# A change to a kernel

A Trainium2 kernel in raw Bass. Each change is traced through the code before it is run; then its result is given, and at the end why.

## The inputs

From the reference program:

~~~python
kernel_name = 'mk_adj_preln_d1_adj_r2_d87f23'
_drawn_inputs = setup_inputs
def setup_inputs(seed: int=0):
    np.random.seed(seed)
    _w = jnp.asarray
    def _rec_inputs():
        import jax
        import jax.numpy as jnp
        _gk = jax.random.key(seed)
        x = -0.0002928 + 1 * jax.random.normal(jax.random.fold_in(_gk, 1), (4096, 512), jnp.float32)
        _a = jax.random.bernoulli(jax.random.fold_in(_gk, 2), 0.000976562, (4096, 4096))
        _a = jnp.logical_or(_a, jnp.swapaxes(_a, -1, -2))
        _a = jnp.logical_or(_a, jnp.eye(4096, dtype=bool))
        _af = _a.astype(jnp.float32)
        adj = _af
        return (x, adj)
    x, adj = _rec_inputs()
    def _L0_gnn_setup():
        import jax, jax.numpy as jnp
        import numpy as np
        import math
        SENT_DIM = 512
        N_SENT = 2048
        key = jax.random.key(seed)
        ks = jax.random.split(key, 8)
        D = SENT_DIM
        s = 1.0 / math.sqrt(D)
        return {'sent_embed': jax.random.normal(ks[0], (N_SENT, D), dtype=jnp.float32), 'adj_tensor': jax.random.randint(ks[1], (N_SENT, N_SENT), 0, 2).astype(jnp.float32), 'W_q': jax.random.uniform(ks[2], (D, D), jnp.float32, -s, s), 'b_q': jax.random.uniform(ks[3], (D,), jnp.float32, -s, s), 'W_k': jax.random.uniform(ks[4], (D, D), jnp.float32, -s, s), 'b_k': jax.random.uniform(ks[5], (D,), jnp.float32, -s, s), 'W_v': jax.random.uniform(ks[6], (D, D), jnp.float32, -s, s), 'b_v': jax.random.uniform(ks[7], (D,), jnp.float32, -s, s)}
    _L0_gnn_all = _L0_gnn_setup()
    _L0_gnn_in = {k: v for k, v in _L0_gnn_all.items() if k in ('W_q', 'b_q', 'W_k', 'b_k', 'W_v', 'b_v')}
    del _L0_gnn_all
    return {'x': x, 'adj': adj, 'L0_gnn_W_q': _L0_gnn_in['W_q'], 'L0_gnn_b_q': _L0_gnn_in['b_q'], 'L0_gnn_W_k': _L0_gnn_in['W_k'], 'L0_gnn_b_k': _L0_gnn_in['b_k'], 'L0_gnn_W_v': _L0_gnn_in['W_v'], 'L0_gnn_b_v': _L0_gnn_in['b_v']}
def setup_inputs(seed=0):
    import zlib
    import numpy as np
    out = dict(_drawn_inputs(seed))
    spreads = {}
    factors = {'L0_gnn_W_q': 5.579,
     'L0_gnn_b_q': 8.0,
     'L0_gnn_W_k': 5.623,
     'L0_gnn_b_k': 8.0,
     'L0_gnn_b_v': 3.31}
    for name, (base, spread) in spreads.items():
        noise = np.random.default_rng([zlib.crc32(name.encode()), seed]).standard_normal(out[name].shape)
        drawn = base * np.exp(spread * noise) if base else spread * noise
        out[name] = jnp.asarray(drawn.astype(out[name].dtype))
    for name, factor in factors.items():
        out[name] = (out[name] * factor).astype(out[name].dtype)
    return out
~~~

## The kernel

This version passes the check below. Parts that the changes do not touch are left out, as marked.

~~~python
from contextlib import ExitStack
import concourse.bass as bass
from concourse import mybir
F32 = mybir.dt.float32
F16 = mybir.dt.float16
I32 = mybir.dt.int32
ALU = mybir.AluOpType
ACT = mybir.ActivationFunctionType
AX_X = mybir.AxisListType.X
ABSMAX = bass.bass_isa.ReduceOp.absmax
P = 128
NODES = 4096
DIM = 512
KC = DIM // P
TILES = NODES // P
CHUNK = 512
CHUNKS = NODES // CHUNK
BLOCKS = CHUNK // P
QUARTERS = 4
GROUP = 4
GROUPS = TILES // GROUP
EPS = 1e-5
SCALE = 1.0 / DIM ** 0.5
MASKED = -10000.0
# ... lines 25 to 29 left out
def adj_preln_attention(nc, x, adj, wq, bq, wk, bk, wv, bv, out):
    ctx = ExitStack()
    with ctx:
        def sb(name, shape, dt):
            return ctx.enter_context(nc.sbuf_tensor(name, shape, dt))
# ... lines 35 to 40 left out
        rows = sb("rows", [P, TILES, DIM], F32)
        v_pair = rows[:, :, :].bitcast(F16)
        ring = [sb(f"ring{u}", [P, NODES], F32) for u in range(2)]
        m_hi = sb("m_hi", [P, KC, DIM], F16)
        m_lo = sb("m_lo", [P, KC, DIM], F16)
# ... lines 46 to 51 left out
        t_rows = sb("t_rows", [P, DIM], F32)
        u_all = sb("u_all", [P, DIM], F32)
        x_again = [sb(f"x_again{u}", [P, DIM], F32) for u in range(2)]
        o_rows = [sb(f"o_rows{u}", [P, DIM], F32) for u in range(2)]
        ident = sb("ident", [P, P], F32)
        s_all = sb("s_all", [P, TILES], F32)
        s_tile = [sb(f"s_tile{u}", [P, 1], F32) for u in range(2)]
# ... lines 59 to 69 stand in the diff
        gain = sb("gain", [P, 1], F32)
        neg_gain = sb("neg_gain", [P, 1], F32)
        gain_inv = sb("gain_inv", [P, 1], F32)
        masked_at = sb("masked_at", [P, 1], F32)
        out_gain = sb("out_gain", [P, 1], F32)
# ... lines 75 to 118 stand in the diff
        stored = [sem("stored_a"), sem("stored_b")]
        class At:
            def __init__(self, half, u):
                self.half, self.u, self.n = half, u, half * 2 + u
            def back(self, k=1):
                d = self.u - k
# ... lines 125 to 130 stand in the diff
                eng.wait_ge(s, value)
        def wide(ap3, n):
            if known(n):
# ... lines 134 to 139 left out
        def tile_of(ap3, n, a, b):
            if known(n):
                return ap3[:, n, a:b]
            return ap3[:, bass.ds(n, 1), a:b].rearrange("p o d -> p (o d)")
        block = ctx.enter_context(nc.Block())
        @block.sync
        def _(sp):
            sp.dma_start(wv_sb, wv.rearrange("(k p) n -> p k n", p=P)).then_inc(S["wv_loaded"], 16)
            sp.dma_start(bv_all[:, :], bv.rearrange("(o n) -> o n", o=1).partition_broadcast(P)
                         .rearrange("p o n -> p (o n)")).then_inc(S["bv_loaded"], 16)
            for j, b in enumerate((bq, bk)):
                sp.dma_start(b_cols[:, j, :], b.rearrange("(k p) -> p k", p=P),
                             allow_slow_non_contiguous=True).then_inc(S["bias_loaded"], 16)
            sp.dma_start(wq_sb, wq.rearrange("(k p) n -> p k n", p=P)).then_inc(S["wqk_loaded"], 16)
# ... lines 154 to 174 stand in the diff
                row, row_back, row_next = start(at.n - 2), start(at.n - 1), start(at.n + 1)
                for q in range(QUARTERS):
                    if has_next:
                        if prev:
                            after(sp, "p_ready", CHUNKS * at.back().n + 2 * q + 2)
# ... lines 180 to 192 stand in the diff
            step(At(1, 1))
            with sp.Fori(2, TILES // 2 - 1) as i:
                step(At(i, 0))
                step(At(i, 1))
            last = TILES // 2 - 1
# ... lines 198 to 201 left out
            for u in range(2):
                sp.wait_ge(stored[u], 16 * (TILES // 2))
        @block.gpsimd
        def _(pool):
            nc.gpsimd.memset(ident[:, :], 0.0).then_inc(S["ident_zero"], 1)
            nc.gpsimd.memset(zeros[:, :], 0.0).then_inc(S["zeros_ready"], 1)
            pool.wait_ge(S["ident_zero"], 1)
            nc.gpsimd.affine_select(out=ident[:, :], in_=ident[:, :], compare_op=ALU.not_equal, fill=1.0,
                                    base=0, pattern=[[-1, P]], channel_multiplier=1
                                    ).then_inc(S["ident_ready"], 1)
            for k in range(2):
# ... lines 213 to 234 stand in the diff
            pe.wait_ge(S["wv_loaded"], 16)
            for k in range(KC):
                for e in range(KC):
# ... lines 238 to 284 stand in the diff
                                       start=(k == 0 and j == 0), stop=(k == KC - 1 and j == 2))
                mm.then_inc(S["t_ready"], 1)
            def transpose_t(at):
                after(pe, "t_copied", at.n + 1)
                after(pe, "tT_lo_ready", at.n)
                for k in range(KC):
                    mm = pe.transpose(tT_bank[:, k, :], t_rows[:, k * P:(k + 1) * P], ident[:, :])
                mm.then_inc(S["tT_ready"], 1)
            def scores(at, c):
# ... lines 294 to 297 left out
                for k in range(KC):
                    for j, (a, b) in enumerate(((tT_hi, hT_hi), (tT_hi, hT_lo), (tT_lo, hT_hi))):
                        mm = pe.matmul(z_bank[c % 2][:, :], a[at.u][:, k, :], b[:, k, span],
                                       start=(k == 0 and j == 0), stop=(k == KC - 1 and j == 2))
                mm.then_inc(S["z_ready"], 1)
            def transpose_p(at, c):
                after(pe, "p_ready", CHUNKS * at.n + c + 1)
                after(pe, "pT_lo_ready", CHUNKS * at.n + c - 1)
                for b in range(BLOCKS):
                    mm = pe.transpose(pT_bank[c % 2][:, b, :], probs[c % 2][:, b * P:(b + 1) * P], ident[:, :])
# ... lines 308 to 314 stand in the diff
                    for s, (a, off) in enumerate(((pT_hi, 0), (pT_hi, DIM), (pT_lo, 0))):
                        mm = pe.matmul(o_bank[at.u][:, :], a[c % 2][:, b, :], v_pair[:, j, off:off + DIM],
                                       start=(c == 0 and b == 0 and s == 0),
                                       stop=(c == CHUNKS - 1 and b == BLOCKS - 1 and s == 2))
                mm.then_inc(S["pv_done"], 1)
            def step(at, own=True, prev=True, older=True, fold=True):
                for c in range(CHUNKS):
                    if own:
                        scores(at, c)
                    if prev:
                        transpose_p(at.back(), c)
                    if c == 0 and older:
                        weigh_v(at.back(2), CHUNKS - 1)
                    if c > 0 and prev:
                        weigh_v(at.back(), c - 1)
                    if c == 2 and fold:
# ... lines 331 to 342 stand in the diff
            with pe.Fori(1, TILES // 2 - 1) as i:
                step(At(i, 0))
                step(At(i, 1))
            last = TILES // 2 - 1
            step(At(last, 0))
            step(At(last, 1), fold=False)
            step(At(last + 1, 0), own=False, fold=False)
            weigh_v(At(last, 1), CHUNKS - 1)
        @block.scalar
# ... lines 352 to 388 stand in the diff
            def exp(at, c):
                if c == 0:
                    after(act, "max_ready", at.n + 1)
                after(act, "pT_ready", CHUNKS * at.n + c - 1)
                nc.scalar.activation(probs[c % 2][:, :], ring[at.u][:, c * CHUNK:(c + 1) * CHUNK], ACT.Exp,
                                     bias=neg_max[at.u][:, 0:1], scale=gain[:, 0:1],
                                     accum_out=sums[at.u][:, c:c + 1]).then_inc(S["p_ready"], 1)
            def high_p(at, c):
                after(act, "pT_ready", CHUNKS * at.n + c + 1)
# ... lines 398 to 433 stand in the diff
            seq = [0]
            def link(ins):
                seq[0] += 1
                ins.then_inc(S["scale_seq"], 1)
                dve.wait_ge(S["scale_seq"], seq[0])
            def flat(ap3):
                return ap3.rearrange("p k n -> p (k n)")
            def magnitude(k):
                after(dve, "mag_reduced", k + 1)
                link(v.tensor_reduce(top[k][:, :], mag_all[k][:, :], AX_X, ALU.max))
                link(v.tensor_scalar(top[k][:, :], top[k][:, :], TINY, None, ALU.max))
                link(v.tensor_scalar(up_inv[k][:, :].bitcast(I32), top[k][:, :].bitcast(I32), EXPONENT, None,
                                     ALU.bitwise_and))
# ... lines 447 to 452 stand in the diff
                for k in range(KC):
# ... lines 454 to 572 stand in the diff
                after(dve, "tT_hi_ready", at.n + 1)
                v.tensor_tensor(tT_lo[at.u][:, :, :], tT_bank[:, :, :], tT_hi[at.u][:, :, :], ALU.subtract
                                ).then_inc(S["tT_lo_ready"], 1)
            def mask(at, c):
# ... lines 577 to 583 left out
                v.scalar_tensor_tensor(out=part, in0=z_bank[c % 2][:, :], scalar=s_tile[at.u][:, 0:1], in1=part,
                                       op0=ALU.add, op1=ALU.mult).then_inc(S["scored"], 1)
# ... lines 586 to 596 left out
            def finish_max(at):
                after(dve, "masked", CHUNKS * at.n + CHUNKS)
                v.tensor_scalar(neg_max[at.u][:, :], run_max[at.u][:, CHUNKS - 1:CHUNKS], neg_gain[:, 0:1], None,
                                ALU.mult).then_inc(S["max_ready"], 1)
# ... lines 601 to 605 left out
            def row_gain(at):
                after(dve, "p_ready", CHUNKS * at.n + CHUNKS)
                v.tensor_reduce(row_sum[:, :], sums[at.u][:, :], AX_X, ALU.add).then_inc(S["sum_ready"], 1)
                after(dve, "sum_ready", at.n + 1)
                v.reciprocal(row_inv[:, :], row_sum[:, :]).then_inc(S["inv_ready"], 1)
# ... lines 611 to 641 stand in the diff
    import concourse.bacc as _bacc
    from concourse import mybir as _mybir
# ... lines 644 to 654 left out
~~~

## The check

Each version is built for the chip and then run in the instruction-level simulator with its race detector on. The run must end, and the outputs must be finite and agree with the reference within bounds. A version can fail by a data race, a semaphore race, a deadlock, NaN or inf, wrong values, a read of memory that it has not written, or a refusal by the build. The simulator fills memory that was never written with NaN and refuses most reads of bytes that still belong to an earlier tile. The race detector takes semaphore waits and drains, with what follows from them, as order. Queue order serves between TensorE's matmuls and transposes, except in the row-tile case below; on another engine it does not order a compute instruction's write after an earlier compute instruction's read, whatever the distance. It also counts as data races, when nothing orders them, two engines on one PSUM bank and 32-partition quadrant, reads included; two matmuls from different row tiles of one tiling mode into one bank and quadrant; and two Pool instructions in which different Q7 cores both read or both write the same 16 partitions, the cores being counted from each operand's start partition. A wait on an engine's compute instruction covers its earlier compute instructions. Most reads of SBUF or PSUM bytes last written under another tensor's name are refused, padding included.

## Change 1, to the kernel above

~~~diff
--- before.py
+++ after.py
@@ -59,11 +59,14 @@
         run_max = [sb(f"run_max{u}", [P, CHUNKS], F32) for u in range(2)]
         neg_max = [sb(f"neg_max{u}", [P, 1], F32) for u in range(2)]
         sums = [sb(f"sums{u}", [P, CHUNKS], F32) for u in range(2)]
+        bv_all = sb("bv_all", [P, DIM], F32)
         row_sum = sb("row_sum", [P, 1], F32)
         row_inv = sb("row_inv", [P, 1], F32)
         row_out = [sb(f"row_out{u}", [P, 1], F32) for u in range(2)]
-        mag = [sb(f"mag{k}", [P, 4], F32) for k in range(2)]
-        mag_all = [sb(f"mag_all{k}", [P, 4], F32) for k in range(2)]
+        mag_v = sb("mag_v", [P, KC], F32)
+        mag_m = sb("mag_m", [P, KC + 1], F32)
+        mag = [mag_v, mag_m]
+        mag_all = [sb("mag_all_v", [P, KC], F32), sb("mag_all_m", [P, KC + 1], F32)]
         top = [sb(f"top{k}", [P, 1], F32) for k in range(2)]
         up = [sb(f"up{k}", [P, 1], F32) for k in range(2)]
         up_inv = [sb(f"up_inv{k}", [P, 1], F32) for k in range(2)]
@@ -75,44 +78,47 @@
         bq_bk = sb("bq_bk", [P, 1], F32)
         b_cols = sb("b_cols", [P, 2, KC], F32)
         zeros = sb("zeros", [P, P], F32)
-        stats = sb("stats", [P, GROUP, 6], F32)
+        stats = sb("stats", [P, 6], F32)
         mean_var = sb("mean_var", [P, GROUP, 2], F32)
-        var_eps = sb("var_eps", [P, GROUP], F32)
-        std = sb("std", [P, GROUP], F32)
-        rstd = sb("rstd", [P, GROUP], F32)
+        mean = sb("mean", [P, TILES], F32)
+        var_eps = sb("var_eps", [P, TILES], F32)
+        root = sb("root", [P, TILES], F32)
+        rstd = sb("rstd", [P, TILES], F32)
         newton = sb("newton", [P, GROUP], F32)
-        wq_sb = ring[1][:, 0:KC * DIM].rearrange("p (k n) -> p k n", k=KC)
-        wk_sb = ring[1][:, KC * DIM:2 * KC * DIM].rearrange("p (k n) -> p k n", k=KC)
-        m_f32 = ring[0][:, 0:KC * DIM].rearrange("p (k n) -> p k n", k=KC)
-        wv_sb = ring[0][:, KC * DIM:2 * KC * DIM].rearrange("p (k n) -> p k n", k=KC)
-        wvT_hi = sb("wvT_hi", [P, KC, DIM], F16)
+        half = KC * DIM
+        wv_sb = ring[0][:, 0:half].rearrange("p (k n) -> p k n", k=KC)
+        wk_sb = ring[0][:, half:2 * half].rearrange("p (k n) -> p k n", k=KC)
+        wq_sb = ring[1][:, 0:half].rearrange("p (k n) -> p k n", k=KC)
+        wvT = ring[1][:, half:2 * half].bitcast(F16).rearrange("p (s k n) -> p s k n", s=2, k=KC)
+        wvT_hi, wvT_lo = wvT[:, 0], wvT[:, 1]
+        m_f32 = rows[:, TILES - GROUP:TILES, :]
         w_all = penalty[0]
         dot_waste = penalty[1]
-        bv_all = t_rows
-        b_wide = x_again[0][:, :].rearrange("p (k n) -> p k n", k=KC)
-        bk_wide = x_again[1][:, :].rearrange("p (k n) -> p k n", k=KC)
+        b_wide, bk_wide = (x_again[u][:, :].rearrange("p (k n) -> p k n", k=KC) for u in range(2))
+        normal = x_again
         v_f32 = o_rows
-        wvT_lo = sb("wvT_lo", [P, KC, DIM], F16)
         z_bank = [pb(f"z{u}", [P, CHUNK]) for u in range(2)]
         pT_bank = [pb(f"pT{u}", [P, BLOCKS, P]) for u in range(2)]
         o_bank = [pb(f"o{u}", [P, DIM]) for u in range(2)]
         t_bank = pb("t", [P, DIM])
         tT_bank = pb("tT", [P, KC, P])
-        m_bank = [z_bank[0], z_bank[1], o_bank[0], o_bank[1]]
-        wvT_bank = [pT_bank[0], pT_bank[1], t_bank[:, :].rearrange("p (k n) -> p k n", k=KC), tT_bank]
+        wvT_bank = [pT_bank[0][:, :, :], pT_bank[1][:, :, :],
+                    t_bank[:, :].rearrange("p (k n) -> p k n", k=KC), tT_bank[:, :, :]]
+        m_bank = [b.rearrange("p k n -> p (k n)") for b in wvT_bank]
         hT_bank = pT_bank
         v_bank = z_bank
         names = """wv_loaded wqk_loaded bias_loaded bv_loaded x_loaded x_back_a x_back_b
-            ident_zero ident_ready zeros_ready credits
+            ident_zero ident_ready zeros_ready
             wvT_ready wide_ready m_ready bias_products_ready
             m_copied u_copied w_copied bqbk_copied mag_ready mag_reduced scale_seq scales_ready
-            wvT_scaled_hi wvT_scaled_lo m_scaled_hi m_scaled_lo bv_scaled u_scaled
-            stats_seq var_ready std_ready normed hT_ready hT_hi_ready hT_lo_ready dots_done
-            v_ready v_summed v_hi_ready v_lo_ready s_all_ready
+            wvT_scaled_hi wvT_scaled_lo m_scaled_hi m_scaled_lo u_scaled
+            stats_ready aggregated var_ready root_ready inv_root newton_seq rstd_ready
+            normed hT_ready hT_hi_ready hT_lo_ready dots_done
+            v_ready v_copied v_lo_ready s_all_ready
             t_ready t_copied tT_ready tT_hi_ready tT_lo_ready s_tile_ready
             z_ready scored penalised masked max_ready
             p_ready pT_ready pT_hi_ready pT_lo_ready o_ready pv_done
-            sum_ready inv_ready row_out_ready relu_done added""".split()
+            sum_ready inv_ready row_out_ready o_scaled finished""".split()
         S = {n: sem(n) for n in names}
         adj_loaded = [[sem(f"adj_loaded{u}{q}") for q in range(QUARTERS)] for u in range(2)]
         x_back = [S["x_back_a"], S["x_back_b"]]
@@ -125,6 +131,8 @@
                 return At(self.half + d // 2, d % 2)
         def known(v):
             return isinstance(v, int)
+        def tile_in(g, j):
+            return At(g * (GROUP // 2) + j // 2, j % 2)
         def after(eng, name, value):
             s = S[name] if isinstance(name, str) else name
             if not known(value) or value > 0:
@@ -154,21 +162,21 @@
             sp.dma_start(wk_sb, wk.rearrange("(k p) n -> p k n", p=P)).then_inc(S["wqk_loaded"], 16)
             x_groups = x.rearrange("(g t p) d -> g p t d", t=GROUP, p=P)
             sp.dma_start(rows[:, 0:GROUP, :], x_groups[0]).then_inc(S["x_loaded"], 16)
-            with sp.Fori(1, GROUPS) as g:
+            with sp.Fori(1, GROUPS - 1) as g:
                 first = sp.snap(g * GROUP)
                 sp.wait_ge(S["x_loaded"], 16 * g)
                 sp.dma_start(rows[:, bass.ds(first, GROUP), :],
                              x_groups[bass.ds(g, 1)].rearrange("o p t d -> (o p) t d")
                              ).then_inc(S["x_loaded"], 16)
+            sp.wait_ge(S["x_loaded"], 16 * (GROUPS - 1))
+            after(sp, "m_scaled_lo", KC)
+            sp.dma_start(rows[:, TILES - GROUP:TILES, :], x_groups[GROUPS - 1]).then_inc(S["x_loaded"], 16)
             def start(n):
                 return n * P if known(n) else sp.snap(n * P)
             def load_adj(at, row, q):
                 w = NODES // QUARTERS
                 sp.dma_start(ring[at.u][:, q * w:(q + 1) * w],
                              adj[bass.ds(row, P), q * w:(q + 1) * w]).then_inc(adj_loaded[at.u][q], 16)
-            after(sp, "m_scaled_lo", 1)
-            after(sp, "m_scaled_hi", 1)
-            after(sp, "wvT_ready", KC)
             for q in range(QUARTERS):
                 load_adj(At(0, 0), 0, q)
             def step(at, has_next=True, stores=True, prev=True, reload=True):
@@ -180,13 +188,14 @@
                         load_adj(at.back(-1), row_next, q)
                     if q == 1 and stores:
                         done = at.back(2)
-                        after(sp, "added", done.n + 1)
+                        after(sp, "finished", done.n + 1)
                         sp.dma_start(out[bass.ds(row, P), :], o_rows[done.u][:, :]).then_inc(stored[done.u], 16)
                     if q == 2 and reload:
                         m = at.back()
-                        after(sp, "added", m.n - 1)
+                        after(sp, "finished", m.n - 1)
                         sp.dma_start(x_again[m.u][:, :], x[bass.ds(row_back, P), :]).then_inc(x_back[m.u], 16)
-            after(sp, "bias_products_ready", 1)
+            after(sp, "v_ready", TILES)
+            after(sp, "dots_done", TILES)
             step(At(0, 0), prev=False, stores=False, reload=False)
             step(At(0, 1), stores=False)
             step(At(1, 0))
@@ -213,22 +222,14 @@
                 after(pool, "mag_ready", k + 1)
                 nc.gpsimd.partition_all_reduce(mag_all[k][:, :], mag[k][:, :], P, ABSMAX
                                                ).then_inc(S["mag_reduced"], 1)
-            def v_low(at):
-                after(pool, "v_hi_ready", at.n + 1)
+            def low_v(at):
+                after(pool, "v_copied", at.n + 1)
                 nc.gpsimd.tensor_tensor(tile_of(v_pair, at.n, DIM, 2 * DIM), v_f32[at.u][:, :],
                                         tile_of(v_pair, at.n, 0, DIM), ALU.subtract
                                         ).then_inc(S["v_lo_ready"], 1)
             with pool.Fori(0, TILES // 2) as i:
-                v_low(At(i, 0))
-                v_low(At(i, 1))
-            def add_x(at):
-                after(pool, "relu_done", at.n + 1)
-                after(pool, x_back[at.u], 16 * at.half + 16)
-                nc.gpsimd.tensor_tensor(o_rows[at.u][:, :], o_rows[at.u][:, :], x_again[at.u][:, :],
-                                        ALU.add).then_inc(S["added"], 1)
-            with pool.Fori(0, TILES // 2) as i:
-                add_x(At(i, 0))
-                add_x(At(i, 1))
+                low_v(At(i, 0))
+                low_v(At(i, 1))
         @block.tensor
         def _(pe):
             pe.wait_ge(S["ident_ready"], 1)
@@ -238,47 +239,39 @@
                     mm = pe.transpose(wvT_bank[k][:, e, :], wv_sb[:, e, k * P:(k + 1) * P], ident[:, :])
                 mm.then_inc(S["wvT_ready"], 1)
             pe.wait_ge(S["wqk_loaded"], 32)
+            pe.wait_ge(S["wide_ready"], 2 * KC)
+            for dst, lhs, rhs in ((o_bank[0], b_wide, wk_sb), (o_bank[1], bk_wide, wq_sb)):
+                for e in range(KC):
+                    pe.matmul(dst[:, :], lhs[:, e, :], rhs[:, e, :], start=(e == 0), stop=(e == KC - 1))
+            for e in range(KC):
+                mm = pe.matmul(z_bank[0][:, 0:1], bk_wide[:, e, :], b_cols[:, 0, e:e + 1],
+                               start=(e == 0), stop=(e == KC - 1))
+            mm.then_inc(S["bias_products_ready"], 1)
             for d in range(KC):
+                after(pe, "wvT_scaled_lo", d + 1)
                 for e in range(KC):
-                    mm = pe.matmul(m_bank[d][:, :], wq_sb[:, e, d * P:(d + 1) * P], wk_sb[:, e, :],
+                    mm = pe.matmul(m_bank[d], wq_sb[:, e, d * P:(d + 1) * P], wk_sb[:, e, :],
                                    start=(e == 0), stop=(e == KC - 1))
                 mm.then_inc(S["m_ready"], 1)
-            pe.wait_ge(S["wide_ready"], 8)
-            after(pe, "wvT_scaled_lo", KC)
-            after(pe, "wvT_scaled_hi", KC)
-            for dst, lhs, rhs in ((wvT_bank[2], b_wide, wk_sb), (wvT_bank[3], bk_wide, wq_sb)):
-                for e in range(KC):
-                    pe.matmul(dst.rearrange("p k n -> p (k n)") if dst is wvT_bank[2] else
-                              dst[:, :, :].rearrange("p k n -> p (k n)"), lhs[:, e, :], rhs[:, e, :],
-                              start=(e == 0), stop=(e == KC - 1))
-            for e in range(KC):
-                mm = pe.matmul(pT_bank[0][:, 0, 0:1], bk_wide[:, e, :], b_cols[:, 0, e:e + 1],
-                               start=(e == 0), stop=(e == KC - 1))
-            mm.then_inc(S["bias_products_ready"], 1)
             def transpose_h(at):
                 after(pe, "normed", at.n + 1)
+                if known(at.n):
+                    after(pe, "m_copied", min(at.n + 1, 2))
                 after(pe, "hT_lo_ready", at.n - 1)
                 for k in range(KC):
-                    mm = pe.transpose(hT_bank[at.u][:, k, :], tile_of(rows, at.n, k * P, (k + 1) * P),
+                    mm = pe.transpose(hT_bank[at.u][:, k, :], normal[at.u][:, k * P:(k + 1) * P],
                                       ident[:, :])
                 mm.then_inc(S["hT_ready"], 1)
             def project_v(at):
                 after(pe, "hT_lo_ready", at.n + 1)
-                after(pe, "v_summed", at.n - 1)
+                after(pe, "v_copied", at.n - 1)
                 for k in range(KC):
                     for j, (a, b) in enumerate(((hT_hi, wvT_hi), (hT_hi, wvT_lo), (hT_lo, wvT_hi))):
                         mm = pe.matmul(v_bank[at.u][:, :], cols(a, k, at.n), b[:, k, :],
                                        start=(k == 0 and j == 0), stop=(k == KC - 1 and j == 2))
                 mm.then_inc(S["v_ready"], 1)
-            after(pe, "bqbk_copied", 1)
-            after(pe, "m_copied", KC)
-            for n in range(TILES):
-                transpose_h(At(n // 2, n % 2))
-                if n:
-                    project_v(At((n - 1) // 2, (n - 1) % 2))
-            project_v(At(TILES // 2 - 1, 1))
             def fold_t(at):
-                after(pe, "tT_hi_ready", at.n)
+                after(pe, "t_copied", at.n)
                 for k in range(KC):
                     for j, (a, b) in enumerate(((hT_hi, m_hi), (hT_hi, m_lo), (hT_lo, m_hi))):
                         mm = pe.matmul(t_bank[:, :], cols(a, k, at.n), b[:, k, :],
@@ -308,7 +301,7 @@
                 mm.then_inc(S["pT_ready"], 1)
             def weigh_v(at, c):
                 if c == 0:
-                    after(pe, "relu_done", at.n - 1)
+                    after(pe, "o_scaled", at.n - 1)
                 after(pe, "pT_lo_ready", CHUNKS * at.n + c + 1)
                 for b in range(BLOCKS):
                     j = c * BLOCKS + b
@@ -331,12 +324,23 @@
                         fold_t(at.back(-1))
                     if c == 3 and fold:
                         transpose_t(at.back(-1))
-            after(pe, "w_copied", 1)
-            after(pe, "u_copied", 1)
-            after(pe, "m_scaled_lo", 1)
-            after(pe, "m_scaled_hi", 1)
-            fold_t(At(0, 0))
-            transpose_t(At(0, 0))
+            def group(g, fold=False):
+                for j in range(GROUP):
+                    at = tile_in(g, j)
+                    transpose_h(at)
+                    if not (known(at.n) and at.n == 0):
+                        project_v(at.back())
+                    if fold and j == 0:
+                        fold_t(At(0, 0))
+                    if fold and j == 1:
+                        transpose_t(At(0, 0))
+            after(pe, "bqbk_copied", 1)
+            group(0)
+            with pe.Fori(1, GROUPS - 1) as g:
+                group(g)
+            after(pe, "m_scaled_lo", KC)
+            group(GROUPS - 1, fold=True)
+            project_v(tile_in(GROUPS - 1, GROUP - 1))
             after(pe, "v_lo_ready", TILES)
             step(At(0, 0), prev=False, older=False)
             step(At(0, 1), older=False)
@@ -352,37 +356,44 @@
         def _(act):
             def flat(ap3):
                 return ap3.rearrange("p k n -> p (k n)")
+            after(act, "scales_ready", 1)
+            for k in range(KC):
+                nc.scalar.activation(wvT_hi[:, k, :], flat(wvT_bank[k]), ACT.Copy, scale=up[0][:, 0:1]
+                                     ).then_inc(S["wvT_scaled_hi"], 1)
+            def square_root(g):
+                after(act, "var_ready", g + 1)
+                span = slice(g * GROUP, (g + 1) * GROUP) if known(g) else bass.ds(g * GROUP, GROUP)
+                nc.scalar.activation(root[:, span], var_eps[:, span], ACT.Sqrt).then_inc(S["root_ready"], 1)
+            square_root(0)
+            square_root(1)
             for d in range(KC):
                 after(act, "m_ready", d + 1)
-                nc.scalar.copy(m_f32[:, d, :], m_bank[d][:, :]).then_inc(S["m_copied"], 1)
-            after(act, "scales_ready", 1)
-            for k in range(KC):
-                b = wvT_bank[k] if k == 2 else wvT_bank[k][:, :, :]
-                nc.scalar.activation(wvT_hi[:, k, :], flat(b), ACT.Copy, scale=up[0][:, 0:1]
-                                     ).then_inc(S["wvT_scaled_hi"], 1)
-            def root(g):
-                after(act, "var_ready", g + 1)
-                nc.scalar.activation(std[:, :], var_eps[:, :], ACT.Sqrt).then_inc(S["std_ready"], 1)
+                nc.scalar.copy(m_f32[:, d, :], m_bank[d]).then_inc(S["m_copied"], 1)
             def high_h(at):
                 after(act, "hT_ready", at.n + 1)
                 nc.scalar.activation(wide(hT_hi, at.n), hT_bank[at.u][:, :, :], ACT.Relu
                                      ).then_inc(S["hT_hi_ready"], 1)
-            def high_v(at):
-                after(act, "v_summed", at.n + 1)
-                nc.scalar.copy(tile_of(v_pair, at.n, 0, DIM), v_f32[at.u][:, :]).then_inc(S["v_hi_ready"], 1)
-            for n in range(TILES):
-                if n % GROUP == 0 and n == 0:
-                    root(0)
-                high_h(At(n // 2, n % 2))
-                if n == 0:
-                    after(act, "scales_ready", 2)
-                    nc.scalar.activation(flat(m_hi[:, :, :]), flat(m_f32), ACT.Copy, scale=up[1][:, 0:1]
-                                         ).then_inc(S["m_scaled_hi"], 1)
-                if n:
-                    high_v(At((n - 1) // 2, (n - 1) % 2))
-                if n % GROUP == GROUP - 2 and n // GROUP + 1 < GROUPS:
-                    root(n // GROUP + 1)
-            high_v(At(TILES // 2 - 1, 1))
+            def copy_v(at):
+                after(act, "v_ready", at.n + 1)
+                nc.scalar.copy(tile_of(v_pair, at.n, 0, DIM), v_bank[at.u][:, :])
+                after(act, "v_lo_ready", at.n - 1)
+                nc.scalar.copy(v_f32[at.u][:, :], v_bank[at.u][:, :]).then_inc(S["v_copied"], 1)
+            def high_m(k):
+                after(act, "scales_ready", 2)
+                nc.scalar.activation(m_hi[:, k, :], m_f32[:, k, :], ACT.Copy, scale=up[1][:, 0:1]
+                                     ).then_inc(S["m_scaled_hi"], 1)
+            def group(g, roots=True, own_m=False, own_t=False):
+                for j in range(GROUP):
+                    at = tile_in(g, j)
+                    high_h(at)
+                    if not (known(at.n) and at.n == 0):
+                        copy_v(at.back())
+                    if own_m:
+                        high_m(j)
+                    if j == 0 and roots:
+                        square_root(g + 1)
+                    if own_t and j == 2:
+                        high_t(At(0, 0))
             def high_t(at):
                 after(act, "tT_ready", at.n + 1)
                 nc.scalar.copy(tT_hi[at.u][:, :, :], tT_bank[:, :, :]).then_inc(S["tT_hi_ready"], 1)
@@ -398,36 +409,27 @@
                 after(act, "pv_done", CHUNKS * at.n + c - 1)
                 nc.scalar.mul(pT_hi[c % 2][:, :, :], pT_bank[c % 2][:, :, :], P_SCALE
                               ).then_inc(S["pT_hi_ready"], 1)
-            def relu_out(at):
-                after(act, "pv_done", CHUNKS * at.n + CHUNKS)
-                after(act, "row_out_ready", at.n + 1)
-                after(act, stored[at.u], 16 * at.half)
-                nc.scalar.activation(o_rows[at.u][:, :], o_bank[at.u][:, :], ACT.Relu,
-                                     scale=row_out[at.u][:, 0:1]).then_inc(S["relu_done"], 1)
-            def step(at, prev=True, older=True, fold=True):
+            def step(at, prev=True, fold=True):
                 for c in range(CHUNKS):
                     if c == 4 and fold:
                         high_t(at.back(-1))
                     if prev:
                         exp(at.back(), c)
-                    if c == 1 and older:
-                        relu_out(at.back(2))
-                    if prev:
                         high_p(at.back(), c)
-            high_t(At(0, 0))
-            after(act, "v_lo_ready", TILES)
-            step(At(0, 0), prev=False, older=False)
-            step(At(0, 1), older=False)
-            step(At(1, 0))
-            step(At(1, 1))
-            with act.Fori(2, TILES // 2 - 1) as i:
+            group(0, roots=False, own_m=True)
+            with act.Fori(1, GROUPS - 1) as g:
+                group(g)
+            group(GROUPS - 1, roots=False, own_t=True)
+            copy_v(tile_in(GROUPS - 1, GROUP - 1))
+            step(At(0, 0), prev=False)
+            step(At(0, 1))
+            with act.Fori(1, TILES // 2 - 1) as i:
                 step(At(i, 0))
                 step(At(i, 1))
             last = TILES // 2 - 1
             step(At(last, 0))
             step(At(last, 1), fold=False)
             step(At(last + 1, 0), fold=False)
-            relu_out(At(last, 1))
         @block.vector
         def _(dve):
             v = nc.vector
@@ -447,6 +449,36 @@
                 link(v.tensor_scalar(up_inv[k][:, :], up_inv[k][:, :], 1.0 / HEADROOM, None, ALU.mult))
                 v.reciprocal(up[k][:, :], up_inv[k][:, :]).then_inc(S["scales_ready"], 1)
                 after(dve, "scales_ready", k + 1)
+            def row_stats(n):
+                v.bn_stats(stats[:, :], tile_of(rows, n, 0, DIM)).then_inc(S["stats_ready"], 1)
+            def aggregate(j):
+                v.bn_aggr(mean_var[:, j, :], stats[:, :]).then_inc(S["aggregated"], 1)
+            def group_span(g):
+                return slice(g * GROUP, (g + 1) * GROUP) if known(g) else bass.ds(g * GROUP, GROUP)
+            def group_var(g):
+                after(dve, "aggregated", GROUP * g + GROUP)
+                v.tensor_copy(mean[:, group_span(g)], mean_var[:, :, 0])
+                v.tensor_scalar(var_eps[:, group_span(g)], mean_var[:, :, 1], EPS, None, ALU.add
+                                ).then_inc(S["var_ready"], 1)
+            def group_rstd(g):
+                r, span = rstd[:, group_span(g)], group_span(g)
+                after(dve, "root_ready", g + 1)
+                v.reciprocal(r, root[:, span]).then_inc(S["inv_root"], 1)
+                after(dve, "inv_root", g + 1)
+                v.tensor_tensor(newton[:, :], r, r, ALU.mult).then_inc(S["newton_seq"], 1)
+                after(dve, "newton_seq", 2 * g + 1)
+                v.scalar_tensor_tensor(out=newton[:, :], in0=newton[:, :], scalar=-0.5, in1=var_eps[:, span],
+                                       op0=ALU.mult, op1=ALU.mult).then_inc(S["newton_seq"], 1)
+                after(dve, "newton_seq", 2 * g + 2)
+                v.scalar_tensor_tensor(out=r, in0=newton[:, :], scalar=1.5, in1=r,
+                                       op0=ALU.add, op1=ALU.mult).then_inc(S["rstd_ready"], 1)
+            def normalise(at):
+                n = slice(at.n, at.n + 1) if known(at.n) else bass.ds(at.n, 1)
+                after(dve, "hT_ready", at.n - 1)
+                v.tensor_scalar(normal[at.u][:, :], tile_of(rows, at.n, 0, DIM), mean[:, n], rstd[:, n],
+                                ALU.subtract, ALU.mult).then_inc(S["normed"], 1)
+            def largest(dst, src):
+                return v.tensor_reduce(dst, src, AX_X, ALU.max, apply_absolute_value=True)
             dve.wait_ge(S["zeros_ready"], 1)
             dve.wait_ge(S["bias_loaded"], 32)
             for j, w in enumerate((b_wide, bk_wide)):
@@ -454,119 +486,94 @@
                     v.tensor_scalar(w[:, k, :], zeros[:, :], b_cols[:, j, k:k + 1], None, ALU.add
                                     ).then_inc(S["wide_ready"], 1)
             dve.wait_ge(S["wv_loaded"], 16)
-            dve.wait_ge(S["bv_loaded"], 16)
-            v.tensor_reduce(mag[0][:, 0:1], flat(wv_sb), AX_X, ALU.max)
-            v.tensor_reduce(mag[0][:, 1:2], flat(wv_sb), AX_X, ALU.min)
-            v.tensor_reduce(mag[0][:, 2:3], bv_all[:, :], AX_X, ALU.max)
-            link(v.tensor_reduce(mag[0][:, 3:4], bv_all[:, :], AX_X, ALU.min))
-            v.tensor_scalar(mag[0][:, 2:4], mag[0][:, 2:4], 1.0 / DIM, None, ALU.mult
-                            ).then_inc(S["mag_ready"], 1)
+            for k in range(KC):
+                last = largest(mag_v[:, k:k + 1], wv_sb[:, k, :])
+            last.then_inc(S["mag_ready"], 1)
             magnitude(0)
-            v.tensor_scalar(bv_all[:, :], bv_all[:, :], up[0][:, 0:1], None, ALU.mult
-                            ).then_inc(S["bv_scaled"], 1)
             v.tensor_scalar(out_gain[:, :], up_inv[0][:, :], 1.0 / P_SCALE, None, ALU.mult)
             for k in range(KC):
                 after(dve, "wvT_scaled_hi", k + 1)
-                b = wvT_bank[k] if k == 2 else wvT_bank[k][:, :, :]
-                v.scalar_tensor_tensor(out=wvT_lo[:, k, :], in0=flat(b), scalar=up[0][:, 0:1],
+                v.scalar_tensor_tensor(out=wvT_lo[:, k, :], in0=flat(wvT_bank[k]), scalar=up[0][:, 0:1],
                                        in1=wvT_hi[:, k, :], op0=ALU.mult, op1=ALU.subtract
                                        ).then_inc(S["wvT_scaled_lo"], 1)
-            dve.wait_ge(S["bias_products_ready"], 1)
-            v.tensor_copy(w_all[:, :], flat(tT_bank[:, :, :])).then_inc(S["w_copied"], 1)
-            v.tensor_copy(bq_bk[:, :], pT_bank[0][:, 0, 0:1]).then_inc(S["bqbk_copied"], 1)
-            v.tensor_copy(u_all[:, :], t_bank[:, :]).then_inc(S["u_copied"], 1)
-            dve.wait_ge(S["u_copied"], 1)
-            after(dve, "m_copied", KC)
-            v.tensor_reduce(mag[1][:, 0:1], flat(m_f32), AX_X, ALU.max)
-            v.tensor_reduce(mag[1][:, 1:2], flat(m_f32), AX_X, ALU.min)
-            v.tensor_reduce(mag[1][:, 2:3], u_all[:, :], AX_X, ALU.max)
-            link(v.tensor_reduce(mag[1][:, 3:4], u_all[:, :], AX_X, ALU.min))
-            v.tensor_scalar(mag[1][:, 2:4], mag[1][:, 2:4], 1.0 / DIM, None, ALU.mult
-                            ).then_inc(S["mag_ready"], 1)
-            STATS = 6
-            def row_stats(g):
+            for g in range(2):
                 after(dve, "x_loaded", 16 * g + 16)
                 for j in range(GROUP):
-                    ins = v.bn_stats(stats[:, j, :], tile_of(rows, g * GROUP + j, 0, DIM))
-                ins.then_inc(S["stats_seq"], 1)
-                after(dve, "stats_seq", STATS * g + 1)
-                for j in range(GROUP):
-                    ins = v.bn_aggr(mean_var[:, j, :], stats[:, j, :])
-                ins.then_inc(S["stats_seq"], 1)
-                after(dve, "stats_seq", STATS * g + 2)
-                v.tensor_scalar(var_eps[:, :], mean_var[:, :, 1], EPS, None, ALU.add
-                                ).then_inc(S["var_ready"], 1)
-            def row_rstd(g):
-                after(dve, "std_ready", g + 1)
-                v.reciprocal(rstd[:, :], std[:, :]).then_inc(S["stats_seq"], 1)
-                after(dve, "stats_seq", STATS * g + 3)
-                v.tensor_tensor(newton[:, :], rstd[:, :], rstd[:, :], ALU.mult).then_inc(S["stats_seq"], 1)
-                after(dve, "stats_seq", STATS * g + 4)
-                v.scalar_tensor_tensor(out=newton[:, :], in0=newton[:, :], scalar=-0.5, in1=var_eps[:, :],
-                                       op0=ALU.mult, op1=ALU.mult).then_inc(S["stats_seq"], 1)
-                after(dve, "stats_seq", STATS * g + 5)
-                v.scalar_tensor_tensor(out=rstd[:, :], in0=newton[:, :], scalar=1.5, in1=rstd[:, :],
-                                       op0=ALU.add, op1=ALU.mult).then_inc(S["stats_seq"], 1)
-                after(dve, "stats_seq", STATS * g + 6)
-            def normalise(g):
-                for j in range(GROUP):
-                    r = tile_of(rows, g * GROUP + j, 0, DIM)
-                    v.tensor_scalar(r, r, mean_var[:, j, 0:1], rstd[:, j:j + 1], ALU.subtract, ALU.mult
-                                    ).then_inc(S["normed"], 1)
+                    row_stats(GROUP * g + j)
+                    after(dve, "stats_ready", GROUP * g + j + 1)
+                    aggregate(j)
+                group_var(g)
+            group_rstd(0)
+            group_rstd(1)
+            dve.wait_ge(S["bias_products_ready"], 1)
+            after(dve, "rstd_ready", 1)
+            normalise(At(0, 0))
+            v.tensor_copy(w_all[:, :], o_bank[1][:, :]).then_inc(S["w_copied"], 1)
+            v.tensor_copy(bq_bk[:, :], z_bank[0][:, 0:1]).then_inc(S["bqbk_copied"], 1)
+            v.tensor_copy(u_all[:, :], o_bank[0][:, :]).then_inc(S["u_copied"], 1)
+            dve.wait_ge(S["u_copied"], 1)
+            largest(mag_m[:, KC:KC + 1], u_all[:, :])
+            for k in range(KC):
+                after(dve, "m_copied", k + 1)
+                last = largest(mag_m[:, k:k + 1], m_f32[:, k, :])
+            link(last)
+            v.tensor_scalar(mag_m[:, KC:KC + 1], mag_m[:, KC:KC + 1], 1.0 / DIM, None, ALU.mult
+                            ).then_inc(S["mag_ready"], 1)
+            magnitude(1)
+            link(v.tensor_scalar(gain[:, :], up_inv[1][:, :], SCALE, None, ALU.mult))
+            v.tensor_scalar(neg_gain[:, :], gain[:, :], -1.0, None, ALU.mult)
+            link(v.reciprocal(gain_inv[:, :], gain[:, :]))
+            v.tensor_scalar(masked_at[:, :], gain_inv[:, :], MASKED, None, ALU.mult)
+            v.tensor_scalar(u_all[:, :], u_all[:, :], up[1][:, 0:1], None, ALU.mult
+                            ).then_inc(S["u_scaled"], 1)
             def row_dot(at):
                 after(dve, "normed", at.n + 1)
-                v.scalar_tensor_tensor(out=dot_waste[:, :], in0=tile_of(rows, at.n, 0, DIM), scalar=0.0,
+                at_n = slice(at.n, at.n + 1) if known(at.n) else bass.ds(at.n, 1)
+                v.scalar_tensor_tensor(out=dot_waste[:, :], in0=normal[at.u][:, :], scalar=0.0,
                                        in1=w_all[:, :], op0=ALU.max, op1=ALU.mult,
-                                       accum_out=s_all[:, at.n:at.n + 1]).then_inc(S["dots_done"], 1)
+                                       accum_out=s_all[:, at_n]).then_inc(S["dots_done"], 1)
             def low_h(at):
                 after(dve, "hT_hi_ready", at.n + 1)
                 v.scalar_tensor_tensor(out=wide(hT_lo, at.n), in0=hT_bank[at.u][:, :, :], scalar=0.0,
                                        in1=wide(hT_hi, at.n), op0=ALU.max, op1=ALU.subtract
                                        ).then_inc(S["hT_lo_ready"], 1)
-            def sum_v(at):
-                after(dve, "v_ready", at.n + 1)
-                after(dve, "v_lo_ready", at.n - 1)
-                v.tensor_tensor(v_f32[at.u][:, :], v_bank[at.u][:, :], bv_all[:, :], ALU.add
-                                ).then_inc(S["v_summed"], 1)
-            dve.wait_ge(S["bv_scaled"], 1)
-            dve.wait_ge(S["w_copied"], 1)
-            row_stats(0)
-            row_rstd(0)
-            for n in range(TILES):
-                g = n // GROUP
-                if n % GROUP == 0:
-                    normalise(g)
-                low_h(At(n // 2, n % 2))
-                row_dot(At(n // 2, n % 2))
-                if n:
-                    sum_v(At((n - 1) // 2, (n - 1) % 2))
-                if n % GROUP == GROUP - 2 and g + 1 < GROUPS:
-                    row_stats(g + 1)
-                if n % GROUP == GROUP - 1 and g + 1 < GROUPS:
-                    row_rstd(g + 1)
-                if n == 0:
-                    magnitude(1)
-                    link(v.tensor_scalar(gain[:, :], up_inv[1][:, :], SCALE, None, ALU.mult))
-                    v.tensor_scalar(neg_gain[:, :], gain[:, :], -1.0, None, ALU.mult)
-                    link(v.reciprocal(gain_inv[:, :], gain[:, :]))
-                    v.tensor_scalar(masked_at[:, :], gain_inv[:, :], MASKED, None, ALU.mult)
-                    v.tensor_scalar(u_all[:, :], u_all[:, :], up[1][:, 0:1], None, ALU.mult
-                                    ).then_inc(S["u_scaled"], 1)
-                if n == 1:
-                    after(dve, "m_scaled_hi", 1)
-                    v.scalar_tensor_tensor(out=flat(m_lo[:, :, :]), in0=flat(m_f32), scalar=up[1][:, 0:1],
-                                           in1=flat(m_hi[:, :, :]), op0=ALU.mult, op1=ALU.subtract
-                                           ).then_inc(S["m_scaled_lo"], 1)
-            sum_v(At(TILES // 2 - 1, 1))
-            after(dve, "dots_done", TILES)
-            v.tensor_scalar(s_all[:, :], s_all[:, :], bq_bk[:, 0:1], up[1][:, 0:1], ALU.add, ALU.mult
-                            ).then_inc(S["s_all_ready"], 1)
-            dve.wait_ge(S["s_all_ready"], 1)
-            dve.wait_ge(S["u_scaled"], 1)
+            def low_m(k):
+                after(dve, "m_scaled_hi", k + 1)
+                v.scalar_tensor_tensor(out=m_lo[:, k, :], in0=m_f32[:, k, :], scalar=up[1][:, 0:1],
+                                       in1=m_hi[:, k, :], op0=ALU.mult, op1=ALU.subtract
+                                       ).then_inc(S["m_scaled_lo"], 1)
+            def group(g, stats_too=True, roots=True, own_m=False, own_t=False, more=True):
+                for j in range(GROUP):
+                    at = tile_in(g, j)
+                    if stats_too:
+                        if j == 0:
+                            after(dve, "x_loaded", 16 * g + 48)
+                        row_stats(at.n + 2 * GROUP)
+                    low_h(at)
+                    if j < GROUP - 1 or more:
+                        if j == GROUP - 1:
+                            after(dve, "rstd_ready", g + 2)
+                        if stats_too:
+                            after(dve, "stats_ready", at.n + 2 * GROUP + 1)
+                        normalise(at.back(-1))
+                    if stats_too:
+                        aggregate(j)
+                    row_dot(at)
+                    if j == 1 and roots:
+                        group_rstd(g + 1)
+                    if own_m:
+                        low_m(j)
+                    if own_t and j == 1:
+                        copy_t(At(0, 0))
+                    if own_t and j == 2:
+                        low_t(At(0, 0))
+                if stats_too:
+                    group_var(g + 2)
             def copy_t(at):
                 after(dve, "t_ready", at.n + 1)
                 after(dve, "tT_ready", at.n)
                 v.tensor_tensor(t_rows[:, :], t_bank[:, :], u_all[:, :], ALU.add).then_inc(S["t_copied"], 1)
+            def copy_s(at):
                 col = s_all[:, at.n:at.n + 1] if known(at.n) else s_all[:, bass.ds(at.n, 1)]
                 v.tensor_copy(s_tile[at.u][:, :], col).then_inc(S["s_tile_ready"], 1)
             def low_t(at):
@@ -611,31 +618,61 @@
                 after(dve, "inv_ready", at.n + 1)
                 v.tensor_tensor(row_out[at.u][:, :], row_inv[:, :], out_gain[:, :], ALU.mult
                                 ).then_inc(S["row_out_ready"], 1)
-            def step(at, own=True, prev=True, fold=True):
+            def finish(at):
+                after(dve, stored[at.u], 16 * at.half)
+                after(dve, "row_out_ready", at.n + 1)
+                after(dve, "pv_done", CHUNKS * at.n + CHUNKS)
+                v.scalar_tensor_tensor(out=o_rows[at.u][:, :], in0=o_bank[at.u][:, :],
+                                       scalar=row_out[at.u][:, 0:1], in1=bv_all[:, :],
+                                       op0=ALU.mult, op1=ALU.add).then_inc(S["o_scaled"], 1)
+                after(dve, x_back[at.u], 16 * at.half + 16)
+                after(dve, "o_scaled", at.n + 1)
+                v.scalar_tensor_tensor(out=o_rows[at.u][:, :], in0=o_rows[at.u][:, :], scalar=0.0,
+                                       in1=x_again[at.u][:, :], op0=ALU.max, op1=ALU.add
+                                       ).then_inc(S["finished"], 1)
+            def step(at, own=True, prev=True, fold=True, older=True):
                 for c in range(CHUNKS):
                     if c == 3 and fold:
                         copy_t(at.back(-1))
+                        copy_s(at.back(-1))
                     if own:
                         mask(at, c)
                         if c == CHUNKS - 1:
                             finish_max(at)
                     if prev:
                         low_p(at.back(), c)
+                    if c == 1 and older:
+                        finish(at.back(2))
                     if c == 4 and fold:
                         low_t(at.back(-1))
                 if prev:
                     row_gain(at.back())
-            copy_t(At(0, 0))
-            low_t(At(0, 0))
-            step(At(0, 0), prev=False)
-            step(At(0, 1))
-            with dve.Fori(1, TILES // 2 - 1) as i:
+            dve.wait_ge(S["w_copied"], 1)
+            dve.wait_ge(S["u_scaled"], 1)
+            group(0, roots=False, own_m=True)
+            with dve.Fori(1, GROUPS - 2) as g:
+                group(g)
+            group(GROUPS - 2, stats_too=False)
+            group(GROUPS - 1, stats_too=False, roots=False, own_t=True, more=False)
+            after(dve, "dots_done", TILES)
+            v.tensor_scalar(s_all[:, :], s_all[:, :], bq_bk[:, 0:1], up[1][:, 0:1], ALU.add, ALU.mult
+                            ).then_inc(S["s_all_ready"], 1)
+            dve.wait_ge(S["s_all_ready"], 1)
+            copy_s(At(0, 0))
+            dve.wait_ge(S["bv_loaded"], 16)
+            after(dve, "v_lo_ready", TILES)
+            step(At(0, 0), prev=False, older=False)
+            step(At(0, 1), older=False)
+            step(At(1, 0))
+            step(At(1, 1))
+            with dve.Fori(2, TILES // 2 - 1) as i:
                 step(At(i, 0))
                 step(At(i, 1))
             last = TILES // 2 - 1
             step(At(last, 0))
             step(At(last, 1), fold=False)
             step(At(last + 1, 0), own=False, fold=False)
+            finish(At(last, 1))
 _INS = ["x", "adj", "L0_gnn_W_q", "L0_gnn_b_q", "L0_gnn_W_k", "L0_gnn_b_k", "L0_gnn_W_v", "L0_gnn_b_v"]
 def kernel(**inputs):
     import numpy as _np
~~~

### Trace

1. Hunks in order.
   - Allocations: `bv_all` becomes its own tensor. `mag_v` is [P,4] and `mag_m` is [P,5]. `stats` shrinks from [P,GROUP,6] to [P,6]. `mean`, `var_eps`, `root` and `rstd` become [P,32].
   - Views: `wv_sb` and `wk_sb` are in `ring[0]`. `wq_sb` and the fp16 `wvT` pair are in `ring[1]`. `m_f32` is the last four tiles of `rows`, and `normal` is `x_again`. `m_bank` reuses the `wvT_bank` banks (pT0, pT1, t, tT).
   - Semaphores: renamed and added (`stats_ready`, `aggregated`, `o_scaled`, `finished` and others).
   - SP: the last x group waits for `m_scaled_lo` 4. Later adj loads wait for `v_ready` and `dots_done` 32.
   - Pool: `add_x` is dropped, and `low_v` follows `v_copied`.
   - PE: bias products go to o0, o1 and z0, M follows them, and `group` loops replace the unrolled loop.
   - ACT: the `wvT_hi` scaling moves to the front, `copy_v` reads PSUM, and the output relu is dropped.
   - DVE: statistics run per tile with a lead of two groups, `normalise` goes into `normal`, and `finish` is added.

2. SP loads. `Fori(1, GROUPS - 1)` runs g = 1..6 with waits 16..96. Then come the waits 112 and `m_scaled_lo` 4, and the last group is loaded to 128. DVE group 0 asks for 48 and group 5 asks for 16*5+48 = 128. `low_m(0..3)` runs in DVE group 0, which needs only 48, so there is no cycle. Do the `m_f32` readers finish before the last load overwrites it? `high_m(k)` precedes `low_m(k)` through `m_scaled_hi`, and the magnitude reductions are earlier on DVE, so `after(sp, "m_scaled_lo", KC)` covers them all.

3. `ring[0]` is overwritten by adj after the same wait. wk and wv are read by PE up to `m_ready` 4, which feeds `m_copied`, the scales and then `m_scaled_lo`. DVE's read of wv comes earlier on DVE. `ring[1]` is loaded after `v_ready` 32, which follows the last reads of `wvT`. `wq_sb` was finished at `m_ready`. Both rings are ordered.

4. Bias products. `wide_ready` 8 gates PE, and u goes to o0 and w to o1. DVE copies `w_all` from `o_bank[1]` and `u_all` from `o_bank[0]`, which matches the old mapping. `normalise(At(0,0))` overwrites `b_wide` only after `bias_products_ready`. M matmul d waits for `wvT_scaled_lo` d+1, so the bank's transposed data has been consumed by then.

5. ACT's first instructions. The lines are `after(act, "scales_ready", 1)` and then `nc.scalar.activation(wvT_hi[:, k, :], flat(wvT_bank[k]), ACT.Copy, ...)`. PE writes those banks in `pe.transpose(wvT_bank[k][:, e, :], ...)` and increments `wvT_ready`. Is this PSUM read ordered after the transposes?
   - `scales_ready` 1 comes from DVE `magnitude(0)`. That depends on `mag_reduced` from Pool, which depends on `mag_ready` from DVE, which depends on `wv_loaded`. PE has no part in that chain.
   - The earlier code had ACT wait for `m_ready` 1..4 before this scaling. PE issues the M matmuls after the transposes, so those waits covered them. SP also waited for `wvT_ready` KC.
   - The new code removes both. The M copies now follow the scaling, because M itself waits for `wvT_scaled_lo`. The printed blocks contain no wait on `wvT_ready`, and all of ACT's opening lines are in the diff.
   - The Trainium skill says engines run in parallel and synchronize only through semaphores, and that two engines in one PSUM bank and quadrant can collide. Nothing orders PE's write of pT0, pT1, t and tT before ACT's read. This is a data race on the first pass.

6. The single `stats` buffer. At start-up the DVE sequence for j is `row_stats`, wait `stats_ready` j+1, `aggregate(j)`, and then `row_stats` for j+1.
   - The write into `stats` for j = 1 comes directly after the read by `bn_aggr` for j = 0. The only wait in this sequence is on the earlier `bn_stats`, and it stands before that read. `aggregated` is waited on only in `group_var`, once per four tiles.
   - The check's rule gives no order to a write after an earlier read on VectorE's queue. The Trainium skill also warns that the DRAIN between Vector instructions is not a data-visibility fence.
   - The old code had four separate slots and waited on `stats_seq` before reusing them. This is a second race, within DVE.
   - In the loop at n = 4, `aggregate(0)` is followed by `row_dot`, which waits on `normed`. That increment comes from a `normalise` older than the aggregate, so the next `row_stats` is again uncovered.

7. Reuse of `normal`. `normalise(n+1)` overwrites the buffer read by `row_dot(n-1)` and by `transpose_h(n-1)`. The PE read is covered by `hT_ready` n.
   - In groups with statistics, `stats_ready` n+9 is incremented by an instruction issued after `row_dot(n-1)`, so that read is covered too.
   - In group 6, at n = 25, `stats_too=False`. `normalise(26)` waits for `hT_ready` 25, and `low_h(25)` waits for `hT_hi_ready` 26. Both descend from `normalise(25)` or earlier, which was issued before `row_dot(24)`. The read by `row_dot(24)` is not covered, which is a third exposure of the same kind.

8. Remaining places.
   - `mag_m`: column 4 is written first, and `link(last)` covers it before the in-place scaling.
   - `copy_v` waits for `v_lo_ready` n-1 before rewriting `v_f32`, which is correct for two buffers.
   - `finish` waits for `stored`, `row_out_ready`, `pv_done` and `o_scaled` before its in-place pass. PE's `weigh_v` waits for `o_scaled` n-1 before reusing an o bank.
   - The arithmetic holds: softmax weights sum to one, so adding unscaled `bv` after the division is equivalent.

9. Weighing. No deadlock or refused operand shows in the printed lines. The missing `wvT_ready` order between PE and ACT is met near the start and holds on every schedule. The `stats` overwrite is equally independent of timing, and the late `normal` reuse adds another. PE's 16 short transposes probably finish before the slower reduce chain, so finite values are likely, but the race detector goes by ordering. The forecast is a data race.

Verdict before the run: it fails with a data race (chance of passing: 3 in 100).

### Result

The version failed with a data race.

~~~text
PsumBankConflict: PSUM bank conflict (core 0): Activation READ(pT0) and the earlier PE WRITE(pT0) both use PSUM bank 2, partitions 0-31, and nothing orders them: the earlier instruction is PE instruction #4 and engine Activation is only synchronized with PE instructions through #0.
Prior Instruction I-334 :  PE Matmult out=[dt.float32@pT0_set+384:[[512, 128], [1, 128]]] in=[dt.float32@ident_set:[[128, 128], [1, 128]], dt.float32@ring0_set+1536:[[4096, 128], [1, 128]]] start_tensor_calc=True stop_tensor_calc=True is_transpose=True tile_size=(128, 128) tile_position=(0, 0)  update:S[wvT_ready]++1
Current Instruction I-2600 : ACT Activation wait:S[scales_ready]>=1 out=[dt.float16@ring1_set+4096:[[8192, 128], [1, 512]]] in=[dt.float32@pT0_set:[[512, 128], [1, 512]], 0, dt.float32@up0_set:[[1, 128], [1, 1]], 0] func=ActivationFunctionType.Copy  update:S[wvT_scaled_hi]++1
~~~

## Trying a fix

Step 5 found this: PE #4, I-334, writes pT0 and raises `wvT_ready`; Activation I-2600 waits only `scales_ready` 1, with PE known through #0. ACT needs `wvT_ready` k+1. Steps 6 and 7 also need waits: `aggregated` for `stats`, and `dots_done` for `normal`.

~~~diff
--- before.py
+++ after.py
@@ -359,4 +359,5 @@
             after(act, "scales_ready", 1)
             for k in range(KC):
+                after(act, "wvT_ready", k + 1)
                 nc.scalar.activation(wvT_hi[:, k, :], flat(wvT_bank[k]), ACT.Copy, scale=up[0][:, 0:1]
                                      ).then_inc(S["wvT_scaled_hi"], 1)
@@ -451,4 +452,5 @@
                 after(dve, "scales_ready", k + 1)
             def row_stats(n):
+                after(dve, "aggregated", n)
                 v.bn_stats(stats[:, :], tile_of(rows, n, 0, DIM)).then_inc(S["stats_ready"], 1)
             def aggregate(j):
@@ -476,4 +478,5 @@
                 n = slice(at.n, at.n + 1) if known(at.n) else bass.ds(at.n, 1)
                 after(dve, "hT_ready", at.n - 1)
+                after(dve, "dots_done", at.n - 1)
                 v.tensor_scalar(normal[at.u][:, :], tile_of(rows, at.n, 0, DIM), mean[:, n], rstd[:, n],
                                 ALU.subtract, ALU.mult).then_inc(S["normed"], 1)
~~~

Each ACT read now follows its bank's last transpose, and `wvT_lo` and M follow it through existing waits. Before `row_stats(n)` exactly n aggregates are issued, and before `normalise(n)` at least n-1 dots, so neither new wait can deadlock. No space is added. The remaining risk is another uncovered reuse that the early stop hid, perhaps in left-out lines of the softmax steps, or an accuracy shift from the new bias handling. Chance of passing: 80 in 100.

The patched version failed with a data race.

~~~text
RaceCondition: Single-core race (core 0)
WRITE(penalty1) without proper synchronization with prior op WRITE(penalty1) which is DVE instruction #252, but this WRITE is only synchronized with DVE instructions through #251.
Prior Instruction I-3608 : DVE TensorScalarPtr wait:S[normed]>=31 out=[dt.float32@penalty1_set:[[512, 128], [1, 512]], dt.float32@s_all_set+30:[[32, 128], [1, 1]]] in=[dt.float32@x_again0_set:[[512, 128], [1, 512]], 0, dt.float32@penalty0_set:[[512, 128], [1, 512]]] op0=AluOpType.max reverse0=False op1=AluOpType.mult reverse1=False apply_transpose=False is_tensor_scalar_addr=False is_scalar_tensor_tensor=True is_tensor_tensor_scan=False negate_second_output=False  update:S[dots_done]++1
[cut]
~~~

### A second try, on top of the first

The first fault is gone, and a fault that it hid shows now. I-3608 is DVE #252, `row_dot` of tile 30 (`normed` 31, column 30), writing `dot_waste`, which is `penalty[1]`. The later instruction is cut; by the code it is `row_dot` of tile 31. Its `normed` 32 reaches only `normalise` of tile 31, #251, issued just before #252. For other tiles after the first, `normalise(at.back(-1))` stands before `row_dot(at)` and its added `dots_done` wait covers the preceding dot. With `more=False` the last tile has no such call, and `low_h`, `copy_t` and `low_t` wait on nothing issued after #252. The change's grouped tail set this off. `row_dot(n)` has to wait for `dots_done` n itself, which orders every overwrite of the scratch, whichever flags its group has.

~~~diff
--- before.py
+++ after.py
@@ -532,4 +532,5 @@
             def row_dot(at):
                 after(dve, "normed", at.n + 1)
+                after(dve, "dots_done", at.n)
                 at_n = slice(at.n, at.n + 1) if known(at.n) else bass.ds(at.n, 1)
                 v.scalar_tensor_tensor(out=dot_waste[:, :], in0=normal[at.u][:, :], scalar=0.0,
~~~

Exactly n dots are issued before `row_dot(n)`, so the wait is always met, and tile 31 now comes after #252. The run already reached the end of the projection phase, so its loops and waits hold up to there. What is untested is the softmax phase with `finish`; its buffers appear ordered by `stored`, `o_scaled`, `finished` and `row_out_ready`. A hidden reuse in left-out mask lines or a value error remains possible. Chance of passing: 82 in 100.

The patched version passed the check.

The run confirms that the waits together pass in the simulator; it was not run on a chip. No run tested the `aggregated` wait or the one in `normalise` alone. The patch cures both reported faults. Between tiles 1 and 30, `row_dot`'s wait repeats order that `normalise` gives. "The change's grouped tail set this off" is incomplete: dropping `sum_v`, whose `v_summed` ACT awaited, also removed order. No printed line reads `dot_waste`, so which of two dots writes it last changes no value in the printed code: the wait in `row_dot` gives the detector its order, whereas the `wvT_ready` wait guards data that is read.

## Why change 1 failed

The rule for the first fault is the check's: two engines on one PSUM bank and quadrant need an order. The Trainium skill's PSUM page also asks for a semaphore guard by bank and quadrant. ACT's `m_ready` waits gave it before the change.

On a chip nothing enforces the order. An overlap raises `PSUM_COLLISION` and corrupts reads, and an early read would take stale data. The 16 transposes would likely finish before the reduce chain, but this was not run.

The second fault is a write after a write. The second result shows that the detector takes no order from VectorE's queue between two writes of `dot_waste`.

Before the change the last two dots were ordered through ACT. `sum_v` of tile 29 was issued after `row_dot` of tile 30. ACT's `high_v` of tile 29 waited for its `v_summed`, and ACT issued `high_h` of tile 31 later. DVE's `low_h` of tile 31 waited for that before the last dot. `copy_v` reads PSUM without DVE, so this path is gone.

The trace in hindsight. Step 5 decided the first failure: it followed `scales_ready` back and named the removed `m_ready` waits. The trace did not find the second one. Step 7 examined who reads `normal` around `row_dot`, but no step examined the scratch that successive dots write. Step 9's "probably finish before the slower reduce chain" is a timing guess that the results do not test. The `stats` race of step 6 and the `normal` race of step 7 hold on the printed waits, but no run reported them: the first stopped earlier, and both tries carried waits for them. The patched version's pass agrees, in the simulator, with steps 2, 3, 4 and 8 about the input loads, the rings, the bias banks and `finish`.

To carry over. When an instruction is moved ahead of others on its queue, or a step that other engines waited for is dropped, list the order that was inherited from it. Check that a remaining wait still leads back to each earlier access of the bytes, scratch outputs and the last loop pass included.
